# A change to a kernel

A Trainium2 kernel in raw Bass. Each change is traced through the code before it is run; then its result is given, and at the end why.

## The inputs

The reference program's inputs, by name, type and shape:

~~~text
x: float32 [64, 32, 512]
cond_128: float32 [64, 128]
fside_S_0: float32 [32]
L0_cond_W0: float32 [128, 128]
L0_cond_b0: float32 [128]
L0_cond_W1: float32 [128, 128]
L0_cond_b1: float32 [128]
L0_cond_W2: float32 [128, 8]
L0_cond_b2: float32 [8]
L0_cond_weight: float32 [8, 32, 32, 1]
L0_cond_bias_k: float32 [8, 32]
L0_attn_in_proj_w: float32 [10304, 512]
L0_attn_conv_weight: float32 [6144, 4]
L0_attn_conv_bias: float32 [6144]
L0_attn_dt_bias: float32 [64]
L0_attn_A_log: float32 [64]
L0_attn_D: float32 [64]
L0_attn_norm_weight: float32 [4096]
L0_attn_out_proj_w: float32 [512, 4096]
L0_cond2_weight: float32 [32, 8, 9]
L0_cond2_c_weight: float32 [32, 128]
L0_ffn_weight: float32 [512, 512]
L0_ffn_bias: float32 [512]
L0_ffn_centroids: float32 [64, 512]
L0_ffn_assignments: int32 [512]
~~~

## The kernel

This version passes the check below. Parts that the changes do not touch are left out, as marked.

~~~python
from contextlib import ExitStack
import concourse.bass as bass
from concourse import mybir
from concourse.alu_op_type import AluOpType as ALU
F32 = mybir.dt.float32
FR = mybir.dt.float32r
I32 = mybir.dt.int32
ACT = mybir.ActivationFunctionType
AX = mybir.AxisListType
NT = 16
NS = 32
XP = 520
RW = 3
RO = 2
# ... lines 15 to 27 stand in the diff
    def __init__(self, sem, events=(0,), step=1):
        self.sem = sem
        self.value = {event: step * (n + 1) for n, event in enumerate(events)}
# ... lines 31 to 34 left out
    def wait_ge(self, signal, event=0):
        value = signal.value[event]
        if self.passed.get(signal, 0) < value:
            self.engine.wait_ge(signal.sem, value)
            self.passed[signal] = value
def bc(a, *shape):
    return a.to_broadcast(list(shape))
def f(a):
    return a.bitcast(F32)
# ... lines 44 to 47 left out
def summed(n, i):
# ... lines 49 to 54 stand in the diff
                          w_ffn, b_ffn, asg, x2s, out):
    ctx = ExitStack()
    with ctx:
        def sb(name, shape, dt=F32):
            return ctx.enter_context(nc.sbuf_tensor(name, shape, dt))
        def signal(name, events=(0,), step=1):
            return Signal(ctx.enter_context(nc.semaphore("s_" + name)), events, step)
        acc = sb("acc", [128, NT, XP])
        xh = sb("xh", [128, 4, 1024], FR)
        xl = sb("xl", [128, 4, 1024], FR)
        wh = sb("wh", [128, 10, 512], FR)
        wl = sb("wl", [128, 10, 512], FR)
# ... lines 67 to 85 left out
        Lt = sb("Lt", [128, 1024])
# ... lines 87 to 89 left out
        yq = sb("yq", [128, 512])
        yg = sb("yg", [128, 512])
        ysum = sb("ysum", [128, 256])
        vr = sb("vr", [128, 4])
        rs = sb("rs", [128, 4])
        mh = sb("mh", [128, 2])
        C = sb("C", [128, C_END])
        P = sb("P", [128, P_END])
        AW = sb("AW", [128, NT, 32])
        bd2 = sb("bd", [128, 3, 128])
        abh2 = sb("ab", [64, 3, 128], FR)
# ... lines 101 to 107 stand in the diff
        avh = yh[:, :, :].rearrange("p b t -> p (b t)")
        avl = yl[:, :, :].rearrange("p b t -> p (b t)")
        xs = big[:, 0:2048].rearrange("p (j t) -> p j t", j=4)
# ... lines 111 to 116 left out
        yss = big[:, 7168:7680].rearrange("p (i t) -> p i t", i=4)
        pmx = gmt[:, 2, :]
        ident = C[:, C_ID:C_ID + 128]
# ... lines 120 to 122 left out
        W0, W1, eT, W2 = gin_t[:, 0:128], gin_t[:, 128:256], gin_t[:, 256:320], gin_t[:, 320:328]
        h1, h2 = yg[:, 0:64], yg[:, 64:128]
        b2t, bkt, attT = sm[:, 0:8], pb[0:8, 0:32], pb[0:8, 64:128]
        lg, eb, att, nm1, sm1, rc1 = sm[:, 8:16], sm[:, 16:24], sm[:, 24:32], sm[:, 32:33], sm[:, 33:34], sm[:, 34:35]
# ... lines 127 to 133 stand in the diff
        fh = xhf[:, 0:2304].rearrange("p (k c) -> p k c", k=4)
        fl = xlf[:, 0:2304].rearrange("p (k c) -> p k c", k=4)
        rwf = rw[:, :, :].rearrange("p a b -> p (a b)")
# ... lines 137 to 149 stand in the diff
            if T < LATE + 4:
# ... lines 151 to 163 stand in the diff
        turns = [(n, m) for n in range(NS) for m in range(10)]
        conved = [(n, m) for n in range(NS) for m in range(6)]
        groups = [(n, g[-1]) for n in range(NS) for g in sums(n)]
        blocks = range(4)
# ... lines 168 to 179 stand in the diff
        mlp, mlp_act = signal("mlp", range(3)), signal("mlpa", range(2))
# ... lines 181 to 184 left out
        cx_pe, cx_ok, w4_ok = signal("cx"), signal("cxm", range(3)), signal("w4")
# ... lines 186 to 196 left out
        proj_ok, evac_ok = signal("proj", turns), signal("ev", turns)
        tap, silu_ok = signal("tap", [(n, m, i) for n, m in conved for i in range(3)]), signal("silu", conved)
        xsd_ok = signal("xsd", tiles)
        av_hi, av_lo = signal("avh", range(NS)), signal("avl", range(NS))
        seg_ok, L_ok = signal("seg", [(n, r) for n in range(NS) for r in range(2)]), signal("L", [(n, r) for n in range(NS) for r in range(2)])
        T_ok = signal("T", [(n, i) for n in range(NS) for i in (1, 3)])
        G_ok, G_masked = signal("G", range(NS)), signal("Gm", range(NS))
        dtx_ok, M_ok, Y_ok = signal("dtx", tiles), signal("M", tiles), signal("Y", tiles)
        y_ok, yg_ok, yq_ok = signal("y", tiles), signal("yg", tiles), signal("yq", tiles)
        y_hi, y_lo, ys1, ys2 = signal("yh", tiles), signal("yl", tiles), signal("ys1", tiles), signal("ys2", tiles)
        S_ok, var_ok, rs_ok = signal("S", groups), signal("var", groups), signal("rs", groups)
# ... lines 208 to 214 stand in the diff
        dense_ok = signal("dn", [(T, c) for T in range(LATE) for c in (0, 1)] + [(T, 1) for T in range(LATE, NT)]
                          + [(T, 0) for T in range(LATE, NT)])
        top, top_neg, f_exp, f_rec = signal("fm", range(NT)), signal("fn", range(NT)), signal("se", range(NT)), signal("frc", range(NT))
        q_ok, res_ok = signal("q", range(NT)), signal("res", range(LATE))
        late_bias, late_dense, late_sum = (signal(k, range(LATE, NT)) for k in ("bq", "dq", "base"))
        pmx_turn, cols_ok, rsel_ok, rsel2_ok, rows_ok = signal("pt"), signal("cs", range(2)), signal("rsel"), signal("rsel2"), signal("rows")
        apart_sel, apart_add = signal("sel2", range(APART)), signal("add", range(APART))
        order_out = (4, 5, 0, 6, 10, 7, 1, 11, 8, 12, 2, 9, 13, 14, 3, 15)
        chosen, stored = signal("fin", [T for T in order_out if T >= APART]), signal("st", order_out, 16)
        def sync_program(e):
            sp = Once(e)
            e.dma_start(gin_t, gin).then_inc(ld_g.sem, 16)
            e.dma_start(P[:, :], prm).then_inc(ld_p.sem, 16)
            e.dma_start(C[:, :], cst).then_inc(ld_c.sem, 16)
            e.dma_start(b2t, b2).then_inc(ld_b2.sem, 16)
# ... lines 230 to 243 stand in the diff
                sp.wait_ge(w_hi, divmod(q - RW, 10))
                e.dma_start(rw[:, q % RW, :], w_in[10 * (u % 8) + m]).then_inc(ld_w[q % RW].sem, 16)
            def load_o(u, j):
                q = 4 * u + j
                if q >= RO:
                    sp.wait_ge(o_lo, divmod(q - RO, 4))
                    sp.wait_ge(o_hi, divmod(q - RO, 4))
                e.dma_start(ro[:, q % RO, :], w_out[4 * (u % 8) + j]).then_inc(ld_o[q % RO].sem, 16)
            def store_x2(T):
                sp.wait_ge(acc_ok, last_acc(T))
                sp.wait_ge(pad, 1)
# ... lines 255 to 270 stand in the diff
                for j in range(4):
# ... lines 272 to 275 left out
                if u == 8:
                    for T in range(8):
                        store_x2(T)
            sp.wait_ge(w_lo, (15, 9))
            for k in (0, 1):
# ... lines 281 to 301 stand in the diff
            sp.wait_ge(stored, order_out[-1])
        def tensor_program(e):
            pe = Once(e)
            def keep_busy(times):
                pe.wait_ge(ones)
                for _ in range(times):
                    e.matmul(PS[:, PP[0], :], yh[:, 0, 0:128], yh[:, 0, :], start=True, stop=True)
            def mix_tile(T, n):
                bd, bank = bd2[:, T % 3, :], X_bank(T)
# ... lines 311 to 323 left out
                if n >= 1:
                    pe.wait_ge(dtx_ok, (n - 1, 3))
                for b, first in ((abh2, True), (abl2, False)):
# ... lines 327 to 333 stand in the diff
                a = 512 * (b % 2)
# ... lines 335 to 339 left out
                else:
                    pe.wait_ge(dtx_ok, ({1: 0, 2: 15, 3: 16}[b], 1))
                i = 0
                for k in range(4):
                    for w, v in ((wdh, xh), (wdh, xl), (wdl, xh)):
                        mm = e.matmul(PS[0:64, PT, :], w[:, 64 * k:64 * k + 64], v[:, k, a:a + 512], start=(i == 0), stop=(i == 11))
                        i += 1
                mm.then_inc(D_ok.sem, 1)
            def dt_turn(b, n):
# ... lines 349 to 353 left out
                for i, src in enumerate((dr[:, 0:128], dr[:, 128:256], da[:, 0:128], da[:, 128:256])):
                    mm = e.transpose(PS[:, SEG[0], 128 * i:128 * i + 128], src, ident)
# ... lines 356 to 416 left out
            def G_all(n):
# ... lines 418 to 422 left out
                for i in range(4):
                    for q in range(4):
                        a = 128 * i + 32 * q
                        mm = e.matmul(PS[32 * q:32 * q + 32, PG, 32 * i:32 * i + 32], Bs[:, a:a + 32], Cs[:, a:a + 32],
                                      start=True, stop=True)
                mm.then_inc(G_ok.sem, 1)
            def Y(n, i):
# ... lines 430 to 441 left out
                for h in range(8):
                    for q in range(2):
                        c, p, a = 64 * (h % 2), slice(64 * q, 64 * q + 64), 256 * r + 64 * (h // 2)
                        mm = e.matmul(PS[c:c + 64, PY[q], a:a + 64], dtx[p, r, 64 * h:64 * h + 64], Mb[p, r, h], start=True, stop=True)
                mm.then_inc(Y_ok.sem, 1)
            def S(n, group):
                pe.wait_ge(ys2, (n, group[-1]))
                if group[0] == 0:
                    if n:
# ... lines 451 to 462 stand in the diff
                pe.wait_ge(y_hi, (n, i))
                pe.wait_ge(y_lo, (n, i))
                pe.wait_ge(o_lo, (u, 3))
                if i == 0:
# ... lines 467 to 476 stand in the diff
                        mm = e.matmul(PS[:, O_bank(n, i), :], v[:, r, 128 * j:128 * j + 128], w[:, j, :], start=(q == 0), stop=(q == 11))
                        q += 1
                mm.then_inc(O_ok.sem, 1)
# ... lines 480 to 486 stand in the diff
                    proj(n, m)
# ... lines 488 to 511 left out
                    if m == 9:
# ... lines 513 to 547 stand in the diff
                pe.wait_ge(f_lo01, 1)
# ... lines 549 to 562 stand in the diff
                        mm = e.matmul(PS[:, ffn_bank(T, c), 0:288], x3_slot(v, T)[:, 128 * k:128 * k + 128],
                                      w[:, k, 288 * c:288 * c + 288], start=(q == 0), stop=(q == 11))
                        q += 1
                mm.then_inc(ff_ok.sem, 1)
            keep_busy(4)
            pe.wait_ge(ld_g)
            e.matmul(PS[:, PT, 0:64], W0, eT, start=True, stop=True).then_inc(mlp.sem, 1)
# ... lines 570 to 578 left out
            e.matmul(PS[:, PY[0], 0:128], C[0:64, C_R:C_R + 128], cb[0:64, 1, 0:128], start=True, stop=True).then_inc(mix.sem, 1)
            e.transpose(PS[0:8, PY[1], 0:64], att, C[0:64, C_ID:C_ID + 64]).then_inc(mix.sem, 1)
            keep_busy(1)
            pe.wait_ge(mix_out, 1)
            e.matmul(PS[0:64, PG, 64:96], attT, bkt, start=True, stop=True).then_inc(mix.sem, 1)
# ... lines 584 to 586 left out
            keep_busy(4)
# ... lines 588 to 609 stand in the diff
                if step - 2 < LATE:
                    ffn(step - 2, 0)
            ffn(LATE, 0)
            pe.wait_ge(pmx_ok, NT - 1)
            pe.wait_ge(x3_lo, NT - 1)
            e.transpose(PS[0:64, PT, 0:128], pmx, ident).then_inc(pmx_turn.sem, 1)
            pe.wait_ge(cols_ok, 1)
            pe.wait_ge(hot)
            e.matmul(PS[:, PG, :], csel, ohf, start=True, stop=True).then_inc(rsel_ok.sem, 1)
# ... lines 619 to 621 left out
        def scalar_program(e):
# ... lines 623 to 639 left out
            def dt_first(b):
                bias = P[0:64, P_DTB:P_DTB + 1]
# ... lines 642 to 722 left out
            def stage(n):
                b = BLOCK_AT.get(n)
                for m in range(10):
# ... lines 726 to 757 left out
                        mixed_hi(4 * b + m - 2)
# ... lines 759 to 777 stand in the diff
                if T >= 2:
                    act.wait_ge(pmx_ok, T - 2)
                e.activation(PS[:, FB[r][1], 288:352], PS[:, FB[r][1], 224:288], ACT.Exp, bias=s4[:, 2 + r:3 + r], scale=10.0,
# ... lines 781 to 803 left out
            x3_biased(0)
            x3_biased(1)
# ... lines 806 to 822 stand in the diff
            e.copy(rows, PS[:, PT, :]).then_inc(rows_ok.sem, 1)
        def vector_program(e):
            dve = Once(e)
            def mixing_weights(T, c):
                n = c - T
                attp = PS[:, PY[0], 0:128].rearrange("p (t k) -> p t k", t=16)
# ... lines 829 to 833 left out
            def mix_operands(T):
# ... lines 835 to 843 left out
                for b, src, done in ((abh2, agbh, ab_hi), (abl2, agbl, ab_lo)):
                    e.tensor_tensor(b[:, T % 3, :].rearrange("p (b o) -> p b o", b=4),
                                    bc(f(src).rearrange("p (u o) -> p u o", u=1), 64, 4, 32),
                                    bc(C[0:64, C_ID + 4 * T:C_ID + 4 * T + 4].rearrange("p (b o) -> p b o", o=1), 64, 4, 32),
                                    ALU.mult).then_inc(done.sem, 1)
            def mixed_lo(T):
                a = 128 * (T % 8)
                src = PS[:, X_bank(T), :].rearrange("p (k t) -> p k t", k=4)
                dve.wait_ge(x_hi, T)
                e.tensor_tensor(xl[:, :, a:a + 128], src, f(xh[:, :, a:a + 128]), ALU.subtract).then_inc(x_lo.sem, 1)
            def side_inputs():
# ... lines 855 to 866 stand in the diff
                    if k == 0:
                        dve.wait_ge(d_exp, b)
                        op = e.tensor_scalar(da[:, :], x_, 2.0, None, ALU.add)
# ... lines 870 to 944 left out
            def y_out(n, i):
# ... lines 946 to 958 left out
                dve.wait_ge(y_ok, (n, i))
                dve.wait_ge(evac_ok, (n, 9))
                if (n, i) >= (0, 2):
                    dve.wait_ge(y_lo, before(n, i))
                e.tensor_tensor(ygb[r].rearrange("p (j t) -> p j t", j=4), y[:, r, :].rearrange("p (j t) -> p j t", j=4),
                                gate[:, :, a:a + 128], ALU.mult).then_inc(yg_ok.sem, 1)
            def variance(n, group):
                a, b, last = group[0], group[-1] + 1, (n, group[-1])
# ... lines 967 to 973 stand in the diff
                dve.wait_ge(O_ok, (n, i))
                dve.wait_ge(rs_ok, (n, summed(n, i)))
# ... lines 976 to 983 stand in the diff
                for m in range(10):
# ... lines 985 to 1034 left out
                        split_o_lo(n // 2, m - 6)
                    if b is not None and 2 <= m <= 5:
# ... lines 1037 to 1043 stand in the diff
                if T == 0:
# ... lines 1045 to 1048 left out
                e.tensor_tensor(spots[T][:, a:b], PS[:, ffn_bank(T, c), 0:b - a], bB[:, a:b], ALU.add).then_inc(dense_ok.sem, 1)
            def ffn_rows(T):
# ... lines 1051 to 1068 left out
                dve.wait_ge(pmx_ok, T - 1)
                e.scalar_tensor_tensor(out=pmx, in0=exq, scalar=rc, in1=pmx, op0=ALU.mult, op1=ALU.max).then_inc(pmx_ok.sem, 1)
                e.tensor_scalar(qs[:, T:T + 1], rc, 0.01, None, ALU.is_gt).then_inc(q_ok.sem, 1)
                if T == NT - 1:
                    dense(T, 1)
                if T >= LATE:
                    return
                dve.wait_ge(q_ok, T)
# ... lines 1077 to 1083 stand in the diff
                if T >= LATE:
                    dve.wait_ge(ff_ok, (T, 0))
                    dve.wait_ge(late_sum, T)
                    e.scalar_tensor_tensor(out=d[:, 0:288], in0=PS[:, ffn_bank(T, 0), 0:288], scalar=qs[:, T:T + 1],
                                           in1=d[:, 0:288], op0=ALU.mult, op1=ALU.add).then_inc(dense_ok.sem, 1)
                    dve.wait_ge(rsel_ok)
                    dve.wait_ge(dense_ok, (T, 0))
                else:
# ... lines 1092 to 1104 stand in the diff
            dve.wait_ge(mlp, 2)
            dve.wait_ge(ld_b2)
            e.tensor_tensor(lg, PS[0:64, PT, 0:8], b2t, ALU.add).then_inc(soft.sem, 1)
            dve.wait_ge(soft, 0)
            e.tensor_reduce(nm1, lg, AX.X, ALU.max, negate=True).then_inc(soft.sem, 1)
# ... lines 1110 to 1140 left out
            e.tensor_scalar(scol[:, :], s4[:, 1:2], -1.0, None, ALU.mult).then_inc(rate_in.sem, 1)
# ... lines 1142 to 1147 left out
            decayed(END, 2)
# ... lines 1149 to 1155 stand in the diff
            for k in (2, 3):
                dve.wait_ge(f_hi, k)
                e.tensor_tensor(fl[:, k, :], raws[k], f(fh[:, k, :]), ALU.subtract).then_inc(f_lo23.sem, 1)
# ... lines 1159 to 1165 stand in the diff
            e.tensor_scalar(ohf, asf, C[0:64, C_IOTA:C_IOTA + 1], None, ALU.is_equal).then_inc(hot.sem, 1)
            e.memset(pmx, 0.0).then_inc(pmx_ok.sem, 1)
            for step in range(2, NT + 2):
                if step <= NT:
                    x3_low(step - 1)
                ffn_rows(step - 2)
            dve.wait_ge(pmx_turn)
            e.tensor_reduce(sm[:, 40:41], PS[0:64, PT, 0:128], AX.X, ALU.max).then_inc(cols_ok.sem, 1)
# ... lines 1174 to 1178 left out
        def gpsimd_program(e):
# ... lines 1180 to 1249 left out
            def late_base(T):
                d, row = spots[T], qs[:, T:T + 1]
                pool.wait_ge(q_ok, T)
                e.tensor_tensor(d[:, 0:288], bB[:, 0:288], bc(row, 128, 288), ALU.mult).then_inc(late_bias.sem, 1)
                pool.wait_ge(dense_ok, (T, 1))
                e.tensor_tensor(d[:, 288:512], d[:, 288:512], bc(row, 128, 224), ALU.mult).then_inc(late_dense.sem, 1)
# ... lines 1256 to 1262 stand in the diff
                pool.wait_ge(res_ok, T)
# ... lines 1264 to 1270 stand in the diff
            mixing_weights(1)
# ... lines 1272 to 1296 left out
def kernel(x, cond_128, fside_S_0, L0_cond_W0, L0_cond_b0, L0_cond_W1, L0_cond_b1, L0_cond_W2, L0_cond_b2,
           L0_cond_weight, L0_cond_bias_k, L0_attn_in_proj_w, L0_attn_conv_weight, L0_attn_conv_bias, L0_attn_dt_bias,
           L0_attn_A_log, L0_attn_D, L0_attn_norm_weight, L0_attn_out_proj_w, L0_cond2_weight, L0_cond2_c_weight,
           L0_ffn_weight, L0_ffn_bias, L0_ffn_centroids, L0_ffn_assignments):
    import numpy as np
    import concourse.bacc as bacc
# ... lines 1303 to 1314 stand in the diff
    for g in range(8):
# ... lines 1316 to 1322 stand in the diff
        cc += [4096 + 128 * g, 5120 + 128 * g] + [512 * g + 128 * j for j in range(4)]
    cwp = np.stack([cw[c:c + 128] for c in cc], axis=1).reshape(128, 192)
    cbp = np.stack([cb[c:c + 128] for c in cc], axis=1)
    Dp = np.repeat(A(L0_attn_D), 64).reshape(32, 128).T
# ... lines 1327 to 1333 stand in the diff
    same = seq[:, None] == seq[None, :]
    cst = np.zeros((128, C_END), np.float32)
    cst[:, C_ID:C_ID + 128] = np.eye(128)
# ... lines 1337 to 1344 stand in the diff
    cst[:, C_V:C_V + 32] = s[:, None] <= np.arange(32)[None, :]
    cst[:, C_B4:C_B4 + 4] = seq[:, None] == np.arange(4)[None, :]
# ... lines 1347 to 1358 stand in the diff
    maps, args = {}, []
    for name, a in arrays.items():
        a = np.ascontiguousarray(a)
        maps[f"in_{name}"] = a
        args.append(nc.dram_tensor(f"in_{name}", a.shape, mybir.dt.from_np(a.dtype), kind="ExternalInput").ap())
    o = nc.dram_tensor("out_x", (16, 128, 512), F32, kind="ExternalOutput").ap()
# ... lines 1365 to 1368 stand in the diff
~~~

## The check

Each version is built for the chip and then run in the instruction-level simulator with its race detector on. The run must end, and the outputs must be finite and agree with the reference within bounds. A version can fail by a data race, a semaphore race, a deadlock, NaN or inf, wrong values, a read of memory that it has not written, or a refusal by the build. The simulator fills memory that was never written with NaN and refuses most reads of bytes that still belong to an earlier tile. The race detector takes semaphore waits and drains, with what follows from them, as order. Queue order serves between TensorE's matmuls and transposes, except in the row-tile case below; on another engine it does not order a compute instruction's write after an earlier compute instruction's read, whatever the distance. It also counts as data races, when nothing orders them, two engines on one PSUM bank and 32-partition quadrant, reads included; two matmuls from different row tiles of one tiling mode into one bank and quadrant; and two Pool instructions in which different Q7 cores both read or both write the same 16 partitions, the cores being counted from each operand's start partition. A wait on an engine's compute instruction covers its earlier compute instructions. Most reads of SBUF or PSUM bytes last written under another tensor's name are refused, padding included.

## Change 1, to the kernel above

~~~diff
--- before.py
+++ after.py
@@ -15,13 +15,13 @@
 LATE, APART = 10, 4
 END = NS - 1
 C_ID, C_U, C_GM, C_WM, C_ONE, C_R, C_V, C_B4, C_T16, C_IOTA, C_END = 0, 128, 256, 384, 512, 640, 768, 800, 804, 820, 821
-P_CW, P_CB, P_D, P_NW, P_B0, P_B1, P_DTB, P_AL, P_FS, P_END = 0, 192, 240, 272, 304, 305, 306, 307, 308, 309
+P_CW, P_CB, P_D, P_NW, P_B0, P_B1, P_DTB, P_AL, P_FS, P_END = 0, 192, 240, 272, 304, 305, 306, 307, 308, 312
 ATANH = (0.3333333366025886, 0.19999853166420317, 0.14296178984803795, 0.10853288028800023, 0.11612164156967222)
 GELU_IN = 128 + 128 + 64 + 8
 PP, PT, PG, PY, PO = (0, 1, 2), 6, 3, (4, 5), (7, 7, 5, 4)
 SEG = (7, 4)
 TB = ((PO[2], PT), (PT, PO[0]))
-FB = ((SEG[0], PP[2]), PY)
+FB = ((SEG[0], PY[0]), (SEG[0], PY[1]))
 BLOCK_AT = {0: 1, 15: 2, 16: 3}
 TURNED = {0: 0, 1: 1, 16: 2, 17: 3}
 class Signal:
@@ -49,6 +49,8 @@
     return next(g[-1] for g in sums(n) if i in g)
 def before(n, i, back=2):
     return divmod(4 * n + i - back, 4)
+def phases(a):
+    return a.rearrange("p (f j) -> p f j", f=4)
 def last_acc(T):
     return 16 * (T // 8) + 14 + (T // 4) % 2, T % 4
 def adaln_attn_ffn_kernel(nc, x, emb, gin, b2, wbank, biask, w_in, w_dt, w_out, prm, cst, cw4, ctxw,
@@ -101,7 +103,7 @@
         sm = sb("sm", [64, 64])
         scol = sb("scol", [128, 1])
         w4 = sb("w4", [128, 3, 32])
-        cxb = sb("cxb", [128, NT])
+        cxb = sb("cxb", [128, 4, NT])
         s4 = sb("s4", [128, 8])
         qs = sb("qs", [128, NT])
         PS = ctx.enter_context(nc.psum_tensor("PS", [128, 8, 512], F32))
@@ -127,7 +129,7 @@
         attx = cb[0:64, 1, 0:128].rearrange("p (t k) -> p t k", t=16)
         attr = big[:, 4096:4224].rearrange("p (t k) -> p t k", t=16)
         wb = big[:, 4224:4480].rearrange("p (o k) -> p o k", o=32)
-        cxt = yq[:, 128:192].rearrange("p (t b) -> p t b", b=4)
+        cxt = yq[:, 0:256].rearrange("p (t b) -> p t b", b=4)
         dt_max, dt_x = pb[:, 0:256], pb[:, 256:512]
         xhf = xh[:, :, :].rearrange("p a b -> p (a b)")
         xlf = xl[:, :, :].rearrange("p a b -> p (a b)")
@@ -137,13 +139,15 @@
         rof = ro[:, :, :].rearrange("p a b -> p (a b)")
         raws = (rwf[:, 0:576], rwf[:, 576:1152], rof[:, 0:576], cb[:, :, :].rearrange("p a b -> p (a b)")[:, 0:576])
         bB = pb[:, :]
-        asi, asf, ohf = xs[0:64, 2, :].bitcast(I32), xs[0:64, 3, :], Lt[0:64, 0:512]
+        asi, asf, ohf = Lt[0:64, 512:1024].bitcast(I32), y[0:64, 1, :], Lt[0:64, 0:512]
         spots = [big[:, 2048 + 512 * T:2560 + 512 * T] for T in range(14)] + [dtx[:, 0, :], dtx[:, 1, :]]
         rows = y[:, 0, :]
         rsel = PS[:, PG, :]
+        def tokens(T):
+            return acc[:, T, :].rearrange("p (f c) -> p f c", f=4)[:, :, 1:129]
         def G_of(T):
-            w = (wh, wl)[(T % 4) // 2][:, :, :].rearrange("p a b -> p (a b)").bitcast(F32)
-            return w[:, 2080 * (T % 2):2080 * (T % 2) + 2080].rearrange("p (b c) -> p b c", b=4)
+            w = (wh, wl)[T // 4 % 2][:, :, :].rearrange("p a b -> p (a b)").bitcast(F32)
+            return w[:, XP * (T % 4):XP * (T % 4) + XP].rearrange("p (b c) -> p b c", b=4)
         def x3_slot(high, T):
             if T < LATE:
                 return (xhf if high else xlf)[:, 2304 + 512 * (T % 3):2816 + 512 * (T % 3)]
@@ -151,13 +155,15 @@
                 return (oh if high else ol)[:, T - LATE, :]
             return (yh if high else yl)[:, T - LATE - 4, :]
         def ffn_bank(T, c):
-            if c == 0 and T >= LATE + 2:
-                return (PP[0], PP[1], FB[0][1], FB[1][1])[T - LATE - 2]
+            if c == 0 and T > LATE:
+                return (PP[0], PP[1], PP[2], FB[0][1], FB[1][1])[T - LATE - 1]
             return FB[T % 2][c]
         def X_bank(T):
             return (PT, PO[0], PY[1], PP[2], PY[0], PO[0], PY[1], PY[0])[T] if T < 8 else PT
         def O_bank(n, i):
-            return PP[2] if (n, i) == (END, 1) else PO[i]
+            return (SEG[0], PT, PY[1], SEG[0])[i] if n == END else PO[i]
+        def S_bank(n):
+            return PY[0] if n == END else PG
         def proj_bank(n, m):
             return PP[(10 * n + m) % 3]
         tiles = [(n, i) for n in range(NS) for i in range(4)]
@@ -168,12 +174,12 @@
         ld_g, ld_p, ld_c, ld_b2 = (signal(k, step=16) for k in ("ld_g", "ld_p", "ld_c", "ld_b2"))
         ld_wb, ld_bk, ld_wd, ld_c4, ld_cx = (signal(k, step=16) for k in ("ld_wb", "ld_bk", "ld_wd", "ld_c4", "ld_cx"))
         ld_x0 = [signal(f"ld_x0{T}", step=16) for T in range(4)]
-        ld_x = [None] + [signal(f"ld_x{c}", step=16) for c in range(1, 4)]
+        ld_x = [None] + [signal(f"ld_x{c}", step=64) for c in range(1, 4)]
         ld_w = [signal(f"ld_w{r}", [divmod(q, 10) for q in range(r, 160, RW)], 16) for r in range(RW)]
         ld_o = [signal(f"ld_o{r}", [divmod(q, 4) for q in range(r, 64, RO)], 16) for r in range(RO)]
         ld_f = [signal(f"ld_f{k}", step=16) for k in range(4)]
         ld_bf, ld_as = signal("ld_bf", step=16), signal("ld_as", step=16)
-        ld_G = [signal(f"ld_G{r}", [(T, j) for T in range(r, NT, 4) for j in range(4)], 16) for r in range(4)]
+        ld_G = [signal(f"ld_G{r}", range(r, NT, 4), 16) for r in range(4)]
         x2_out = [signal(f"x2_out{c}", range(4 * c, 4 * c + 4), 16) for c in range(4)]
         half_neg, fill, ones, table = signal("mh"), signal("fill"), signal("ones"), signal("table")
         pad, uf_ok = signal("pad", range(2)), signal("uf", range(2))
@@ -208,7 +214,7 @@
         O_ok, acc_ok = signal("O", tiles), signal("acc", tiles)
         f_hi, f_lo01, f_lo23 = signal("fh", range(4)), signal("fl0", range(2)), signal("fl1", range(2))
         hot_in, hot, pmx_ok = signal("oh0"), signal("oh1"), signal("pm", range(-1, NT))
-        conv_ok, x3_ok, x3t = signal("cv", range(NT)), signal("x3", range(NT)), signal("xt", range(NT))
+        conv_ok, x3_ok, x3t = signal("cv", range(4)), signal("x3", [(T, g) for T in range(NT) for g in range(4)]), signal("xt", range(NT))
         x3_hi, x3_lo = signal("x3h", range(NT)), signal("x3l", range(NT))
         halves = [(T, c) for T in range(NT) for c in ((1, 0) if T < LATE else (1,))] + [(T, 0) for T in range(LATE, NT)]
         ff_ok = signal("ff", halves)
@@ -230,14 +236,15 @@
             e.dma_start(big[:, 4224:4480], wbank).then_inc(ld_wb.sem, 16)
             e.dma_start(bkt, biask).then_inc(ld_bk.sem, 16)
             for T in range(4):
-                e.dma_start(acc[:, T, 4:516], x[T]).then_inc(ld_x0[T].sem, 16)
+                e.dma_start(tokens(T), phases(x[T])).then_inc(ld_x0[T].sem, 16)
             for m in range(RW):
                 e.dma_start(rw[:, m, :], w_in[m]).then_inc(ld_w[m].sem, 16)
             e.dma_start(cb[:, 0, 0:256], w_dt).then_inc(ld_wd.sem, 16)
             e.dma_start(y[:, 1, 0:96], cw4).then_inc(ld_c4.sem, 16)
-            e.dma_start(yq[:, 0:128], ctxw).then_inc(ld_cx.sem, 16)
+            e.dma_start(Lt[:, 512:1024], ctxw).then_inc(ld_cx.sem, 16)
             for c in range(1, 4):
-                e.dma_start(acc[:, 4 * c:4 * c + 4, 4:516], x[4 * c:4 * c + 4].rearrange("t p d -> p t d")).then_inc(ld_x[c].sem, 16)
+                for T in range(4 * c, 4 * c + 4):
+                    e.dma_start(tokens(T), phases(x[T])).then_inc(ld_x[c].sem, 16)
             def load_w(u, m):
                 q = 10 * u + m
                 sp.wait_ge(w_lo, divmod(q - RW, 10))
@@ -255,16 +262,15 @@
                 e.dma_start(x2s[T], acc[:, T, :]).then_inc(x2_out[T // 4].sem, 16)
             def load_G(T):
                 sp.wait_ge(x2_out[T // 4], 4 * (T // 4) + 3)
-                if T < 4:
-                    sp.wait_ge(proj_ok, (END, 4 if T % 2 == 0 else 8))
-                else:
-                    sp.wait_ge(conv_ok, T - 4)
-                for j in range(4):
-                    src = bass.AP(x2s.tensor, T * 128 * XP + j, [[XP, 32], [32 * XP, 4], [1, 520 - j]])
-                    e.dma_start(G_of(T)[32 * j:32 * j + 32, :, 0:520 - j], src).then_inc(ld_G[T % 4].sem, 16)
+                if T < 8:
+                    sp.wait_ge(proj_ok, (END, 4))
+                else:
+                    sp.wait_ge(conv_ok, T // 4 - 2)
+                src = bass.AP(x2s.tensor, T * 128 * XP, [[XP // 4, 128], [32 * XP, 4], [1, XP // 4]])
+                e.dma_start(G_of(T), src).then_inc(ld_G[T % 4].sem, 16)
             def store(T, done):
                 sp.wait_ge(done, T)
-                e.dma_start(out[T], acc[:, T, 4:516]).then_inc(stored.sem, 16)
+                e.dma_start(phases(out[T]), tokens(T)).then_inc(stored.sem, 16)
             for m in range(RW, 10):
                 load_w(0, m)
             for u in range(16):
@@ -281,21 +287,20 @@
                 e.dma_start(raws[k], w_ffn[k]).then_inc(ld_f[k].sem, 16)
             sp.wait_ge(o_lo, (15, 3))
             e.dma_start(raws[2], w_ffn[2]).then_inc(ld_f[2].sem, 16)
-            for T in (0, 2, 1, 3):
+            for T in range(8):
                 load_G(T)
             sp.wait_ge(silu_ok, (END, 5))
             e.dma_start(raws[3], w_ffn[3]).then_inc(ld_f[3].sem, 16)
             e.dma_start(bB, b_ffn).then_inc(ld_bf.sem, 16)
-            sp.wait_ge(T_ok, (END, 3))
-            for j in range(4):
-                sp.wait_ge(xsd_ok, (END, j))
+            sp.wait_ge(M_ok, (END, 3))
             e.dma_start(asi, asg).then_inc(ld_as.sem, 16)
             for T in range(8, 12):
                 store_x2(T)
-            for T in range(4, NT):
-                if T == 9:
-                    for t in range(12, 16):
-                        store_x2(t)
+            for T in range(8, 12):
+                load_G(T)
+            for T in range(12, 16):
+                store_x2(T)
+            for T in range(12, 16):
                 load_G(T)
             for T in order_out:
                 store(T, apart_add if T < APART else chosen)
@@ -327,7 +332,7 @@
                     e.matmul(PS[:, bank, :].rearrange("p (k t) -> p k t", k=4), onr,
                              bc(b[:, T % 3, :].rearrange("p (k t) -> p k t", k=1), 64, 4, 128), start=first, stop=False)
                 for k in range(4):
-                    mm = e.matmul(PS[:, bank, 128 * k:128 * k + 128], acc[:, T, 4 + 128 * k:132 + 128 * k], bd,
+                    mm = e.matmul(PS[:, bank, 128 * k:128 * k + 128], tokens(T)[:, k], bd,
                                   start=False, stop=(k == 3))
                 mm.then_inc(X_ok.sem, 1)
             def dt_product(b):
@@ -451,12 +456,14 @@
                         pe.wait_ge(var_ok, (n - 1, 3))
                     else:
                         pe.wait_ge(cx_ok, 0)
+                    if n == END:
+                        pe.wait_ge(y_ok, (n, 3))
                 elif group == (1, 2):
                     pe.wait_ge(G_masked, n + 1)
                 else:
                     pe.wait_ge(var_ok, (n, group[0] - 1))
                 for i in group:
-                    mm = e.matmul(PS[:, PG, 256 + i:257 + i], yss[:, i, :], C[:, C_ONE:C_ONE + 1], start=True, stop=True)
+                    mm = e.matmul(PS[:, S_bank(n), 256 + i:257 + i], yss[:, i, :], C[:, C_ONE:C_ONE + 1], start=True, stop=True)
                 mm.then_inc(S_ok.sem, 1)
             def O(n, i):
                 r, u = i % 2, n // 2
@@ -467,10 +474,10 @@
                     pe.wait_ge(dtx_ok, (n, 3))
                 elif i == 1 and n < END:
                     pe.wait_ge(acc_ok, (n, 0))
-                elif i == 1:
-                    pe.wait_ge(evac_ok, (n, 7))
-                else:
+                elif i >= 2:
                     pe.wait_ge(y_ok, (n, 3))
+                if (n, i) == (END, 3):
+                    pe.wait_ge(acc_ok, (n, 0))
                 q = 0
                 for j in range(4):
                     for v, w in ((yh, oh), (yh, ol), (yl, oh)):
@@ -480,7 +487,9 @@
             def context():
                 pe.wait_ge(ld_cx)
                 pe.wait_ge(G_masked, 0)
-                e.matmul(PS[:, PG, 128:192], yq[:, 0:128], eT, start=True, stop=True).then_inc(cx_pe.sem, 1)
+                for g in range(4):
+                    mm = e.matmul(PS[:, PG, 256 + 64 * g:320 + 64 * g], Lt[:, 512 + 128 * g:640 + 128 * g], eT, start=True, stop=True)
+                mm.then_inc(cx_pe.sem, 1)
             def stage(n):
                 b = BLOCK_AT.get(n)
                 for m in range(10):
@@ -513,35 +522,34 @@
                         turn_x(n, 1)
                         Y(n, 0)
                         Y(n, 1)
-            def conv2(T):
-                pe.wait_ge(ld_G[T % 4], (T, 3))
-                if T >= 2:
-                    pe.wait_ge(x3_ok, T - 2)
-                else:
-                    pe.wait_ge(evac_ok, (END, 8 + T))
-                for q, off in enumerate((0, 4)):
-                    for b in range(4):
-                        e.matmul(PS[32 * b:32 * b + 32, PP[T % 2], :], w4[:, q, :], G_of(T)[:, b, off:off + 512],
-                                 start=(q == 0), stop=False)
-            def conv2_last_tap(T):
-                for b in range(4):
-                    for t in (T, T + 1):
-                        r = (b + t) % 4
-                        p = slice(32 * r, 32 * r + 32)
-                        mm = e.matmul(PS[32 * b:32 * b + 32, PP[t % 2], :], w4[p, 2, :], G_of(t)[p, b, 8 - r:520 - r],
-                                      start=False, stop=True)
-                        if b == 3:
-                            mm.then_inc(conv_ok.sem, 1)
+            def conv2(c):
+                if c:
+                    pe.wait_ge(x3_ok, (4 * c - 1, 3))
+                else:
+                    pe.wait_ge(evac_ok, (END, 9))
+                    pe.wait_ge(var_ok, (END - 1, 3))
+                    pe.wait_ge(G_masked, END)
+                    pe.wait_ge(w4_ok)
+                for t in range(4):
+                    pe.wait_ge(ld_G[t], 4 * c + t)
+                for a in range(3):
+                    for t in range(4):
+                        for k in range(4):
+                            for b in range(4):
+                                g = (b + k) % 4
+                                p = slice(32 * g, 32 * g + 32)
+                                mm = e.matmul(PS[32 * b:32 * b + 32, g, 128 * t:128 * t + 128], w4[p, a, :],
+                                              G_of(4 * c + t)[p, b, a:a + 128], start=(a == 0), stop=(a == 2))
+                mm.then_inc(conv_ok.sem, 1)
             def turn(T):
-                pe.wait_ge(x3_ok, T)
-                if T >= 2:
-                    pe.wait_ge(x3_lo, T - 2)
-                elif T == 0:
-                    pe.wait_ge(dtx_ok, (END, 3))
-                else:
-                    pe.wait_ge(var_ok, (END, 3))
-                for k in range(4):
-                    mm = e.transpose(PS[:, (PT, PG)[T % 2], 128 * k:128 * k + 128], xs[:, T % 2, 128 * k:128 * k + 128], ident)
+                pe.wait_ge(x3_ok, (T, 3))
+                if T:
+                    pe.wait_ge(x3_lo, T - 1)
+                else:
+                    pe.wait_ge(acc_ok, (END, 1))
+                turned = PS[:, PT, :].rearrange("p (f b g o) -> p g b f o", f=4, b=4, g=4)
+                for g in range(4):
+                    mm = e.transpose(turned[:, g], xs[:, T % 4, 128 * g:128 * g + 128], ident)
                 mm.then_inc(x3t.sem, 1)
             def ffn(T, c):
                 pe.wait_ge(x3_lo, T)
@@ -549,14 +557,15 @@
                 pe.wait_ge(f_lo23, 1)
                 if c == 0 and T >= LATE + 4:
                     pe.wait_ge(dense_ok, (T, 1))
-                elif c == 0 and T >= LATE + 2:
-                    pe.wait_ge(x3_ok, T + 2)
+                elif c == 0 and T > LATE:
+                    pe.wait_ge(x3_ok, (NT - 1, 3))
+                elif c == 0 and T:
+                    pe.wait_ge(dense_ok, (T - 1, 0))
                 elif T >= 2:
-                    pe.wait_ge(dense_ok, (T - 2, c))
-                    if c == 1:
-                        pe.wait_ge(pmx_ok, T - 2)
-                else:
-                    pe.wait_ge(acc_ok, (END, 1) if T == 0 else (END, 3))
+                    pe.wait_ge(dense_ok, (T - 2, 1))
+                    pe.wait_ge(pmx_ok, T - 2)
+                else:
+                    pe.wait_ge(acc_ok, (END, 3))
                 q = 0
                 for k in range(4):
                     for v, w in ((True, fh), (True, fl), (False, fh)):
@@ -588,22 +597,18 @@
             for n in range(NS):
                 stage(n)
             conv2(0)
-            conv2(1)
-            conv2_last_tap(0)
             O(END, 0)
             Y(END, 2)
             Y(END, 3)
             O(END, 1)
             S(END, (0, 1))
-            turn(0)
             O(END, 2)
             O(END, 3)
+            turn(0)
             S(END, (2, 3))
             for step in range(2, NT + 2):
-                if step < NT and step % 2 == 0:
-                    conv2(step)
-                    conv2(step + 1)
-                    conv2_last_tap(step)
+                if step + 2 < NT and step % 4 == 2:
+                    conv2((step + 2) // 4)
                 if step <= NT:
                     turn(step - 1)
                 ffn(step - 2, 1)
@@ -759,19 +764,22 @@
                     if m == 8:
                         expo(n)
             def x3_biased(T):
-                act.wait_ge(conv_ok, T)
-                if T >= 2:
-                    act.wait_ge(x3t, T - 2)
+                act.wait_ge(conv_ok, T // 4)
+                act.wait_ge(cx_ok, 2)
+                if T >= 4:
+                    act.wait_ge(x3t, T - 4)
                 else:
                     act.wait_ge(T_ok, (END, 3))
-                e.activation(xs[:, T % 2, :], PS[:, PP[T % 2], :], ACT.Identity, bias=cxb[:, T:T + 1]).then_inc(x3_ok.sem, 1)
+                for g in range(4):
+                    e.activation(xs[:, T % 4, 128 * g:128 * g + 128], PS[:, g, 128 * (T % 4):128 * (T % 4) + 128], ACT.Identity,
+                                 bias=cxb[:, g, T:T + 1]).then_inc(x3_ok.sem, 1)
             def x3_high(T):
                 act.wait_ge(x3t, T)
                 if T >= LATE:
                     act.wait_ge(O_ok, (END, 3))
                 elif T >= 3:
                     act.wait_ge(ff_ok, (T - 3, 0))
-                e.copy(x3_slot(True, T), PS[:, (PT, PG)[T % 2], :]).then_inc(x3_hi.sem, 1)
+                e.copy(x3_slot(True, T), PS[:, PT, :]).then_inc(x3_hi.sem, 1)
             def ffn_exp(T):
                 r = T % 2
                 act.wait_ge(top_neg, T)
@@ -806,17 +814,18 @@
             for i in (2, 3):
                 y_high(END, i)
                 y_square(END, i)
-            x3_high(0)
+            x3_biased(2)
+            x3_biased(3)
             for k in range(4):
                 act.wait_ge(ld_f[k])
                 act.wait_ge(proj_ok, (END, 9))
                 e.copy(fh[:, k, :], raws[k]).then_inc(f_hi.sem, 1)
+            x3_high(0)
             for step in range(2, NT + 2):
-                if step < NT and step % 2 == 0:
-                    x3_biased(step)
-                    x3_biased(step + 1)
                 if step <= NT:
                     x3_high(step - 1)
+                if step + 2 < NT:
+                    x3_biased(step + 2)
                 ffn_exp(step - 2)
             act.wait_ge(rsel2_ok)
             act.wait_ge(yg_ok, (END, 3))
@@ -855,12 +864,13 @@
                 dve.wait_ge(ld_c4)
                 e.tensor_tensor(w4[:, :, :].rearrange("p q o -> p (q o)"), y[:, 1, 0:96], C[:, C_WM:C_WM + 96], ALU.mult).then_inc(w4_ok.sem, 1)
                 dve.wait_ge(cx_pe)
-                e.tensor_tensor(cxt, PS[:, PG, 128:192].rearrange("p (t b) -> p t b", b=4),
-                                bc(C[:, C_B4:C_B4 + 4].rearrange("p (o b) -> p o b", o=1), 128, 16, 4), ALU.mult).then_inc(cx_ok.sem, 1)
+                e.tensor_tensor(cxt, PS[:, PG, 256:512].rearrange("p (t b) -> p t b", b=4),
+                                bc(C[:, C_B4:C_B4 + 4].rearrange("p (o b) -> p o b", o=1), 128, 64, 4), ALU.mult).then_inc(cx_ok.sem, 1)
                 dve.wait_ge(cx_ok, 0)
-                e.tensor_reduce(yq[:, 192:208], cxt, AX.X, ALU.add).then_inc(cx_ok.sem, 1)
+                e.tensor_reduce(yq[:, 256:320], cxt, AX.X, ALU.add).then_inc(cx_ok.sem, 1)
                 dve.wait_ge(cx_ok, 1)
-                e.tensor_scalar(cxb[:, :], yq[:, 192:208], P[:, P_FS:P_FS + 1], None, ALU.add).then_inc(cx_ok.sem, 1)
+                e.tensor_tensor(cxb[:, :, :], yq[:, 256:320].rearrange("p (g t) -> p g t", g=4),
+                                bc(P[:, P_FS:P_FS + 4].rearrange("p (g o) -> p g o", o=1), 128, 4, NT), ALU.add).then_inc(cx_ok.sem, 1)
             def dt_series(b, first, last):
                 d, x_ = dt_max, dt_x
                 for k in range(first, last):
@@ -967,7 +977,7 @@
                 dve.wait_ge(S_ok, last)
                 if n >= 1:
                     dve.wait_ge(rs_ok, (n - 1, summed(n - 1, group[-1])))
-                e.tensor_scalar(vr[:, a:b], PS[:, PG, 256 + a:256 + b], 1.0 / 512.0, 1e-5, ALU.mult, ALU.add).then_inc(var_ok.sem, 1)
+                e.tensor_scalar(vr[:, a:b], PS[:, S_bank(n), 256 + a:256 + b], 1.0 / 512.0, 1e-5, ALU.mult, ALU.add).then_inc(var_ok.sem, 1)
             def add_out(n, i):
                 half, g, tb = who(n)
                 T = 8 * half + 4 * tb + i
@@ -976,8 +986,8 @@
                 dve.wait_ge(X_ok, T)
                 if n >= 2 and g >= 1:
                     dve.wait_ge(acc_ok, (n - 2, i))
-                e.scalar_tensor_tensor(out=acc[:, T, 4:516], in0=PS[:, O_bank(n, i), :], scalar=rs[:, i:i + 1],
-                                       in1=acc[:, T, 4:516], op0=ALU.mult, op1=ALU.add).then_inc(acc_ok.sem, 1)
+                e.scalar_tensor_tensor(out=tokens(T), in0=phases(PS[:, O_bank(n, i), :]), scalar=rs[:, i:i + 1],
+                                       in1=tokens(T), op0=ALU.mult, op1=ALU.add).then_inc(acc_ok.sem, 1)
             def stage(n):
                 b = BLOCK_AT.get(n)
                 series = {0: (0, {1: (0, 2), 2: (2, 4), 3: (4, 7), 4: (7, 9), 5: (9, 12)})}.get(n)
@@ -1037,7 +1047,7 @@
                         mixed_lo(4 * b + m - 2)
             def x3_low(T):
                 dve.wait_ge(x3_hi, T)
-                e.tensor_tensor(x3_slot(False, T), PS[:, (PT, PG)[T % 2], :], f(x3_slot(True, T)), ALU.subtract).then_inc(x3_lo.sem, 1)
+                e.tensor_tensor(x3_slot(False, T), PS[:, PT, :], f(x3_slot(True, T)), ALU.subtract).then_inc(x3_lo.sem, 1)
             def dense(T, c):
                 a, b = ((0, 288), (288, 512))[c]
                 dve.wait_ge(ff_ok, (T, c))
@@ -1077,7 +1087,7 @@
                 if T < APART:
                     e.tensor_scalar(d, d, qs[:, T:T + 1], None, ALU.mult).then_inc(res_ok.sem, 1)
                 else:
-                    e.scalar_tensor_tensor(out=d, in0=d, scalar=qs[:, T:T + 1], in1=acc[:, T, 4:516],
+                    e.scalar_tensor_tensor(out=phases(d), in0=phases(d), scalar=qs[:, T:T + 1], in1=tokens(T),
                                            op0=ALU.mult, op1=ALU.add).then_inc(res_ok.sem, 1)
             def choose(T):
                 d = spots[T]
@@ -1092,13 +1102,13 @@
                     dve.wait_ge(rsel_ok)
                     dve.wait_ge(res_ok, T)
                 dve.wait_ge(x2_out[T // 4], 4 * (T // 4) + 3)
-                e.copy_predicated(acc[:, T, 4:516], rsel.bitcast(I32), d).then_inc(chosen.sem, 1)
+                e.copy_predicated(tokens(T), phases(rsel.bitcast(I32)), phases(d)).then_inc(chosen.sem, 1)
             e.memset(mh[:, :], -0.5).then_inc(half_neg.sem, 1)
             e.memset(Lt[:, 0:512], 1.0).then_inc(fill.sem, 1)
             dve.wait_ge(fill)
             e.tensor_copy(yh[:, 0, :], Lt[:, 0:512]).then_inc(ones.sem, 1)
-            e.memset(acc[:, :, 0:4], 0.0).then_inc(pad.sem, 1)
-            e.memset(acc[:, :, 516:520], 0.0).then_inc(pad.sem, 1)
+            for c in (0, 129):
+                e.memset(acc[:, :, :].rearrange("p t (f c) -> p t f c", f=4)[:, :, :, c], 0.0).then_inc(pad.sem, 1)
             dve.wait_ge(ld_c)
             e.tensor_copy(onr, C[0:64, C_ONE:C_ONE + 128]).then_inc(uf_ok.sem, 1)
             e.tensor_copy(uf[:, :], C[:, C_U:C_U + 128]).then_inc(uf_ok.sem, 1)
@@ -1149,7 +1159,6 @@
             decayed(END, 3)
             y_out(END, 2)
             y_out(END, 3)
-            x3_low(0)
             variance(END, (0, 1))
             add_out(END, 0)
             add_out(END, 1)
@@ -1159,7 +1168,9 @@
             variance(END, (2, 3))
             add_out(END, 2)
             add_out(END, 3)
+            x3_low(0)
             dve.wait_ge(ld_as)
+            dve.wait_ge(yq_ok, (END, 3))
             e.tensor_copy(asf, asi).then_inc(hot_in.sem, 1)
             dve.wait_ge(hot_in)
             dve.wait_ge(M_ok, (END, 3))
@@ -1256,7 +1267,7 @@
                 pool.wait_ge(late_bias, T)
                 pool.wait_ge(late_dense, T)
                 pool.wait_ge(acc_ok, last_acc(T))
-                e.tensor_tensor(d, d, acc[:, T, 4:516], ALU.add).then_inc(late_sum.sem, 1)
+                e.tensor_tensor(phases(d), phases(d), tokens(T), ALU.add).then_inc(late_sum.sem, 1)
             def finish_apart(T):
                 d = spots[T]
                 pool.wait_ge(rows_ok)
@@ -1264,7 +1275,7 @@
                 pool.wait_ge(x2_out[T // 4], 4 * (T // 4) + 3)
                 e.tensor_tensor(d, d, rows, ALU.mult).then_inc(apart_sel.sem, 1)
                 pool.wait_ge(apart_sel, T)
-                e.tensor_tensor(acc[:, T, 4:516], acc[:, T, 4:516], d, ALU.add).then_inc(apart_add.sem, 1)
+                e.tensor_tensor(tokens(T), tokens(T), phases(d), ALU.add).then_inc(apart_add.sem, 1)
             pool.wait_ge(bd_ok, 3)
             for T in range(4):
                 split_w_lo(0, T)
@@ -1303,12 +1314,13 @@
     from concourse.bass_utils import run_bass_kernel_spmd
     A = np.asarray
     cat = np.concatenate
-    xa = A(x).reshape(16, 128, 512)
+    by_phase = np.arange(512).reshape(128, 4).T.reshape(512)
+    xa = A(x)[:, :, by_phase].reshape(16, 128, 512)
     embT = A(cond_128).T
     gin = cat([A(L0_cond_W0), A(L0_cond_W1), embT, A(L0_cond_W2)], axis=1)
     b2 = np.tile(A(L0_cond_b2)[None, :], (64, 1))
     wbank = np.tile(A(L0_cond_weight)[..., 0].transpose(2, 1, 0).reshape(32, 256), (4, 1))
-    wi = A(L0_attn_in_proj_w)
+    wi = A(L0_attn_in_proj_w)[:, by_phase]
     def lay(rows):
         return wi[rows].T.reshape(4, 128, 128).transpose(1, 0, 2).reshape(128, 512)
     rows = []
@@ -1316,7 +1328,7 @@
         rows += [8192 + 128 * g, 9216 + 128 * g] + [4096 + 512 * g + 128 * j for j in range(4)] + [512 * g + 128 * j for j in range(4)]
     w_in = np.stack([lay(slice(r, r + 128)) for r in rows])
     w_dt = wi[10240:10304].T.reshape(4, 128, 64).transpose(1, 0, 2).reshape(128, 256)
-    w_out = A(L0_attn_out_proj_w).T.reshape(32, 128, 512)
+    w_out = A(L0_attn_out_proj_w)[by_phase].T.reshape(32, 128, 512)
     cw, cb = A(L0_attn_conv_weight), A(L0_attn_conv_bias)
     cc = []
     for g in range(8):
@@ -1327,7 +1339,7 @@
     nw = A(L0_attn_norm_weight).reshape(32, 128).T
     dtb = np.tile(A(L0_attn_dt_bias), 2)[:, None]
     alog = np.tile(A(L0_attn_A_log), 2)[:, None]
-    prm = cat([cwp, cbp, Dp, nw, A(L0_cond_b0)[:, None], A(L0_cond_b1)[:, None], dtb, alog, np.tile(A(fside_S_0), 4)[:, None]], axis=1)
+    prm = cat([cwp, cbp, Dp, nw, A(L0_cond_b0)[:, None], A(L0_cond_b1)[:, None], dtb, alog, np.tile(A(fside_S_0).reshape(4, 8).T, (16, 1))], axis=1)
     p = np.arange(128)
     s = p % 32
     seq = p // 32
@@ -1337,8 +1349,9 @@
     cst[:, C_U:C_U + 128] = same & (p[:, None] > p[None, :])
     t = np.arange(64)
     cst[:, C_GM:C_GM + 64] = (t[None, :] // 32 == seq[:, None] % 2) & (t[None, :] % 32 >= s[:, None])
-    m4 = (s[:, None] // 8) == (np.arange(32)[None, :] // 8)
-    cst[:, C_WM:C_WM + 96] = cat([m4, m4, m4], axis=1)
+    q = np.arange(96)
+    tap = 4 * (q // 32)[None, :] + (p % 4)[:, None] - (q % 32 // 8)[None, :]
+    cst[:, C_WM:C_WM + 96] = (tap >= 0) & (tap <= 8)
     cst[:, C_ONE:C_ONE + 128] = 1.0
     b = np.arange(64)
     cst[:64, C_R:C_R + 128] = (b[:, None] % 4) == seq[None, :]
@@ -1347,12 +1360,11 @@
     cst[:64, C_T16:C_T16 + 16] = (b[:, None] // 4) == np.arange(16)[None, :]
     cst[:, C_IOTA] = p
     w2 = A(L0_cond2_weight)
-    wt = np.tile(w2.transpose(1, 2, 0), (4, 1, 1))
-    cw4 = np.concatenate([np.stack([wt[:, j], wt[:, 4 + j], wt[:, 8]], axis=1) for j in range(4)]).reshape(128, 96)
-    ctxw = np.tile(A(L0_cond2_c_weight).T, (1, 4))
-    w_ffn = cat([A(L0_ffn_weight).T, A(L0_ffn_centroids).T], axis=1).reshape(4, 128, 576)
-    b_ffn = np.tile(cat([A(L0_ffn_bias), np.zeros(64, np.float32)])[None, :], (128, 1))
-    asg = np.tile(A(L0_ffn_assignments)[None, :], (64, 1))
+    cw4 = w2[(8 * seq[:, None] + (q % 8)[None, :]), (s // 4)[:, None], np.clip(tap, 0, 8)]
+    ctxw = cat([np.tile(A(L0_cond2_c_weight)[8 * g:8 * g + 8].T, (1, 16)) for g in range(4)], axis=1)
+    w_ffn = cat([A(L0_ffn_weight)[by_phase].T, A(L0_ffn_centroids).T], axis=1)[by_phase].reshape(4, 128, 576)
+    b_ffn = np.tile(cat([A(L0_ffn_bias)[by_phase], np.zeros(64, np.float32)])[None, :], (128, 1))
+    asg = np.tile(A(L0_ffn_assignments)[by_phase][None, :], (64, 1))
     arrays = dict(x=xa, emb=embT, gin=gin, b2=b2, wbank=wbank, biask=A(L0_cond_bias_k), w_in=w_in, w_dt=w_dt, w_out=w_out,
                   prm=prm, cst=cst, cw4=cw4, ctxw=ctxw, w_ffn=w_ffn, b_ffn=b_ffn, asg=asg)
     nc = bacc.Bacc("TRN2", target_bir_lowering=False, num_devices=1, dynamic_dma_scratch_size=1024)
@@ -1365,4 +1377,4 @@
     x2s = nc.dram_tensor("x2s", (16, 128, XP), F32, kind="Internal").ap()
     adaln_attn_ffn_kernel(nc, *args, x2s, o)
     r = run_bass_kernel_spmd(nc, [maps], core_ids=[0])
-    return r.results[0]["out_x"].reshape(64, 32, 512)
+    return r.results[0]["out_x"].reshape(64, 32, 4, 128).transpose(0, 1, 3, 2).reshape(64, 32, 512)
~~~

### Trace

1. Hunks in order.
 - Constants: `P_END` 312; `FB` second banks become 4 and 5.
 - Helpers: `phases` splits 512 columns into four runs.
 - `cxb` becomes [128,4,16]; `cxt` widens to `yq[:, 0:256]`.
 - `asi`, `asf` move to `Lt[0:64, 512:1024]` and `y[0:64, 1, :]`. `tokens(T)` is a [128,4,128] view with row pitch 130. `G_of` packs four slots of 2080 columns per half of `wh`/`wl`, instead of two.
 - `ffn_bank`, `O_bank`, new `S_bank` (bank 4 at END, else 3).
 - Signals: `ld_x` step 64; `ld_G[r]` one event per T at 16; `conv_ok` four events; `x3_ok` four per tile.
 - Sync: token loads, one DMA per `load_G`, eight loads up front, then 8..11 and 12..15.
 - Tensor: `mix_tile` operand, S, O, `context` (four products), `conv2(c)` by four tiles in banks 0..3, `turn` in bank 6 alone, `ffn` waits, tail order.
 - Scalar: `x3_biased` in four pieces, tail order. Vector: context sums, `variance`, `add_out`, `dense` chain, pads, tail. Pool: `tokens` views.
 - Host: phase permutation of columns and weights.

2. Pads and layout. `tokens` covers columns 1..128 of each 130-wide phase. The memsets write columns 0 and 129 of each phase, giving two `pad` increments; `store_x2` waits for `sp.wait_ge(pad, 1)`, value 2. All 520 columns are written before x2s is stored. Closed.

3. `load_G` source: `[[XP // 4, 128], [32 * XP, 4], [1, XP // 4]]`. Partition p starts at 130p, so p = 4·row + phase over rows 0..31, and b steps 32 rows. The largest offset in a tile is 130·127 + 3·16640 + 129 = 66559, the last element of 128·520. In bounds.

4. Does the convolution arithmetic match? Output d = 4j + f_out with input phase f_in at column j + a uses tap 4a + f_in − f_out, exactly the host's `tap`, masked to 0..8 by `C_WM`. The bias has partition (b, f, o): `ctxw` repeats eight outputs 16 times per g, and `prm` adds four columns, 308..311. Consistent.

5. Row tiles in `conv2`. Operands start at partition 32g and the output goes to bank g, partitions 32b. Each row tile has its own bank, so no two row tiles share a bank and quadrant. That conflict does not arise.

6. Are banks 0..3 free for `conv2(0)`? It waits for `evac_ok (END, 9)`, `var_ok (END - 1, 3)` and `G_masked END`. `S(END)` moved to bank 4 through `S_bank`, behind `y_ok (n, 3)`. The END outputs use 7, 6, 5, 7, the last behind `acc_ok (n, 0)`. The moves cohere.

7. Accumulation in `conv2`. The order is a, t, k, b with `start=(a == 0)`. Take bank 0, quadrant 0.
 - a=0, t=0 writes columns 0..127 with start and sets their bits.
 - a=0, t=1 writes 128..255 with start. The Trainium skill's PSUM page says a first matmul clears the bits of the whole 2 KiB bank over the quadrants written, so the bits of columns 0..127 are cleared.
 - After t=3 only columns 384..511 carry bits.
 - a=1, t=0 has start false and finds clear bits, so it overwrites the a=0 sum. The same happens for t=1 and t=2.
 - a=2 then adds to a=1.
 Three of every four tiles lose the a=0 products. Every value stays finite. This is a definite fault in the numbers.

8. `ld_G` semaphores, walked by hand. `for T in range(8): load_G(T)` issues T=0 on `ld_G[0]`, then 1, 2, 3, then T=4 on `ld_G[0]` again. The waits in front of T=4 are `x2_out[1]` at 64 and `proj_ok (END, 4)`, which T=0 already passed. Neither says that load 0 has finished. So two 16-increments on one semaphore can be in flight together.

9. Does anything wait for the intermediate value? `conv2(0)` runs `pe.wait_ge(ld_G[t], 4 * c + t)`; for t=0 the event is T=0, value 16. After both loads the semaphore reaches 32. The 16 can be met by load 4's increments, or by a mixture, with load 0 unfinished. The DMA page of the Trainium skill states that completion is not FIFO per issuing engine and that two DMAs sharing a semaphore can satisfy a wait before the first has landed.

10. Could a later line or the queue close it? The removed rule `sp.wait_ge(conv_ok, T - 4)` held T=4 until `conv2(0)` had consumed its load; the new branch `if T < 8` drops it for 4..7. Issue order on the Sync queue is not completion order. By contrast `ld_x` has four DMAs but one event of 64, and `x2_out` is waited only at its final 64. Those waits need every increment; `ld_G`'s do not. Not closed.

11. Other slot checks. G slots use 2080 of 5120 columns, within products m=0..4, and `proj_ok (END, 4)` covers those reads. For T≥8, `conv_ok` T//4−2 gives 0 then 1: the readers of the same half. Sound.

12. Progress. `conv2(0)` needs loads 0..3, whose stores happened at `u == 8`. `conv2(3)` needs stores 12..15, which need `acc_ok` through (END, 3). The tail issues it at step 10, after O(END, 3). No cycle appears.

13. `asf` overwrites `y[:, 1]`, which DVE's own gate product read. The wait `dve.wait_ge(yq_ok, (END, 3))` was added; the producer of that signal is not printed. `asi` waits for `M_ok (END, 3)`; the readers of `Lt` are not printed either. Likewise the first L write of `Lt[:, 512:1024]` against `context` is left out. No verdict rests on these.

14. `turn`: `turned[:, g]` is a strided four-dimensional fp32 output of 128 elements in bank 6. Each transpose writes its own columns and nothing accumulates. It waits for `x3_lo` T−1, so the previous readers are done.

15. Weighing. Step 7 spoils values on every schedule. Steps 8 to 10 give a wait for 16 that two unordered DMAs can meet, reached by the first `conv2` in the run and a matter of missing order rather than timing. The forecast is that the race detector stops on `ld_G` first, as a semaphore race.

Verdict before the run: it fails with a semaphore race (chance of passing: 4 in 100).

### Result

The version failed with a semaphore race.

~~~text
SemaphoreRace: PE (I-11923) waits for semaphore $127 s_ld_G0 >= 16, which can be met by SP (I-763) (incremented it to 16) and also by SP (I-768) (incremented it to 32): on hardware the wait may pass after either.
~~~

## Trying a fix

Steps 8 to 10 found it: PE's wait for s_ld_G0 >= 16 is load 0's event, while SP's I-763 and I-768, reaching 16 and 32, are loads 0 and 4. `ld_G[1..3]` share the slip. Step 7's lost `a=0` sums are mended too.

~~~diff
--- before.py
+++ after.py
@@ -180,5 +180,5 @@
         ld_f = [signal(f"ld_f{k}", step=16) for k in range(4)]
         ld_bf, ld_as = signal("ld_bf", step=16), signal("ld_as", step=16)
-        ld_G = [signal(f"ld_G{r}", range(r, NT, 4), 16) for r in range(4)]
+        ld_G = [signal(f"ld_G{c}", step=64) for c in range(4)]
         x2_out = [signal(f"x2_out{c}", range(4 * c, 4 * c + 4), 16) for c in range(4)]
         half_neg, fill, ones, table = signal("mh"), signal("fill"), signal("ones"), signal("table")
@@ -268,5 +268,5 @@
                     sp.wait_ge(conv_ok, T // 4 - 2)
                 src = bass.AP(x2s.tensor, T * 128 * XP, [[XP // 4, 128], [32 * XP, 4], [1, XP // 4]])
-                e.dma_start(G_of(T), src).then_inc(ld_G[T % 4].sem, 16)
+                e.dma_start(G_of(T), src).then_inc(ld_G[T // 4].sem, 16)
             def store(T, done):
                 sp.wait_ge(done, T)
@@ -531,8 +531,7 @@
                     pe.wait_ge(G_masked, END)
                     pe.wait_ge(w4_ok)
+                pe.wait_ge(ld_G[c])
                 for t in range(4):
-                    pe.wait_ge(ld_G[t], 4 * c + t)
-                for a in range(3):
-                    for t in range(4):
+                    for a in range(3):
                         for k in range(4):
                             for b in range(4):
~~~

Each group of four loads now has its own semaphore, and its wait for 64 needs all four increments of 16, so no other load can stand in. The semaphore count stays four. With `t` outside `a`, each tile's three products finish before the next start clears the bank's bits; finished data stays. The last matmul still signals `conv_ok`. What remains is a hidden ordering fault in the rewritten tail or a left-out line. Chance of passing: 80 in 100.

The patched version passed the check.

The run confirms that the patched version passes, on the simulator and not on a chip. It cures the fault: the wait for 64 counts all four loads. No overlap is given up, as the four old waits already stood before the first product. That I-763 and I-768 are loads 0 and 4 is an inference, since the message names no tile. The loop swap was never run alone, so its need is not proven.

## Why change 1 failed

The rule is in the DMA page of the Trainium skill: two DMAs in flight on one semaphore can let a wait for the first one's count pass before it has landed; trn2 showed stale partitions in one test program. A chip could therefore read stale tiles. Before the change, `sp.wait_ge(conv_ok, T - 4)` held each reuse of a slot semaphore until the earlier tile had been convolved.

The trace in hindsight. The forecast was right, and steps 8 to 10 decided it. Step 1 is false where it says "four slots of 2080 columns per half"; `G_of` takes `XP`, 520 columns per slot, 2080 for all four, as step 11 has it. Step 7's cleared bits recount correctly by the PSUM page: tiles t=0, 1, 2 lose a=0. No run showed that, since the race stopped first; the patched version lacks it, finishing all a for one t before the next `start`. Step 13 left `Lt` and `yq_ok` open on omitted lines; the patched version, which keeps those waits, raised no fault there, though the lines themselves stay unprinted.

To carry over. When a change prefetches more DMA loads, check each semaphore for a second load that is ordered neither after the first load's completion nor after the wait for its lower count; either give the second load another semaphore, or hold it until one of these has happened, or wait only for the total of all issued. Issue order on one queue is not enough.
